# A change to a kernel

A Trainium2 kernel in raw Bass. Each change is traced through the code before it is run; then its result is given, and at the end why.

## The inputs

From the reference program:

~~~python
kernel_name = 'mk_recurrent_d1_jaxref_r4_1ce301'
~~~

The reference program's inputs, by name, type and shape:

~~~text
L0_attn_x: float32 [2, 2048, 256]
L0_attn_W_qkv: float32 [768, 256]
L0_attn_W_proj: float32 [256, 256]
L0_attn_b_proj: float32 [256]
L0_attn_ln_gamma: float32 [256]
L0_attn_ln_beta: float32 [256]
L0_attn_spatial_centers: float32 [256, 2]
L0_ffn_wqkv: float32 [2, 256, 1536]
L0_ffn_q_scale: float32 [2, 64]
L0_ffn_k_scale: float32 [2, 64]
L0_ffn_wo: float32 [2, 512, 256]
L0_ffn_ln_g: float32 [2, 256]
L0_ffn_ln_b: float32 [2, 256]
L0_ffn_w1: float32 [2, 256, 1364]
L0_ffn_b1: float32 [2, 1364]
L0_ffn_w2: float32 [2, 682, 256]
L0_ffn_b2: float32 [2, 256]
~~~

## The kernel

This version passes the check below. Parts that the changes do not touch are left out, as marked.

~~~python
from contextlib import ExitStack
import numpy as np
import concourse.bass as bass
from concourse import mybir
P = 128
F32 = mybir.dt.float32
BF16 = mybir.dt.bfloat16
ALU = mybir.AluOpType
ACT = mybir.ActivationFunctionType
AX = mybir.AxisListType
RMAX = bass.bass_isa.ReduceOp.max
BANK = 512
B, N, D = 2, 2048, 256
T = B * N
HEADS, HD = 16, 16
SCALE = float(HD) ** -0.5
PTS = 256
LN_EPS = 1e-5
CHUNK = 512
NCHUNK = T // CHUNK
JT = CHUNK // P
NMB = 2 * D // P
QC = N // CHUNK
KB = N // P
STEPS = B * QC * KB
GROUPS = B * QC
PARTS = 3
TERM_ROWS = 6 * HD
SHIFT_ROWS = 2
CT = 32
AUG = TERM_ROWS + SHIFT_ROWS
LEAD = KB + 5
MSTEP = 13
PRING = 16
SRING = 3
ST_USES = STEPS + GROUPS
PAIRS = STEPS // 2
PV_USES = KB // 4 * 2
PVH = GROUPS * PV_USES
VW = 32
LAYERS = 2
WINDOW = 128
NWIN = N // WINDOW
LH, LD = 8, 64
INNER = LH * LD
PAIR = P // LD
NPAIR = LH // PAIR
HID = int(D * 4 * 2 / 3)
HB = 6
HP = -(-HID // HB)
QK_SCALE = 8.0
NORM_MIN = 1e-12
MASKED = 1e25
ITEMS = LAYERS * B
DIST_MIN = 1e-6
BIAS_STRENGTH = 0.1
PV_PLAN = {9: (0, 0, 0), 11: (0, 0, 1), 13: (0, 4, 0), 15: (0, 4, 1),
           1: (-1, 8, 0), 3: (-1, 8, 1), 4: (-1, 12, 0), 6: (-1, 12, 1)}
HALF = CHUNK // 2
SUMS_STEP = 6
FIRST_STEP = 9
def build(nc, x, wqkT, wvT, wpT, b_proj, gamma, beta, centers, centersT, wqkv, qk_gain, qk_gain_swapped, rotary,
          wo, ln_gain, ln_bias, w1, b1, w2, b2, out):
    xT_dram = nc.dram_tensor("xT_scratch", (2, P, T), F32, kind="Internal").ap()
    q_dram = nc.dram_tensor("q_parts", (HEADS, PARTS * HD, T), BF16, kind="Internal").ap()
    k_dram = nc.dram_tensor("k_parts", (HEADS, PARTS * HD, T), BF16, kind="Internal").ap()
    res_dram = nc.dram_tensor("res_scratch", (T, D), F32, kind="Internal").ap()
    acc_dram = nc.dram_tensor("acc_scratch", (B, HEADS, P, N), F32, kind="Internal").ap()
    with ExitStack() as top:
        def sem(name):
            return top.enter_context(nc.semaphore(name))
        banks = top.enter_context(nc.psum_tensor("banks", [P, 8, BANK], F32))
        def keep(name, shape, dt):
            return top.enter_context(nc.sbuf_tensor(name, shape, dt))
        ident = keep("ident", [P, P], F32)
        identb = keep("identb", [P, P], BF16)
        wqkv_sb = keep("wqkv_sb", [P, LAYERS, 2, 3 * INNER], F32)
        w1_sb = keep("w1_sb", [P, LAYERS, 2, 2 * HB * HP], F32)
        w2_sb = keep("w2_sb", [HP, LAYERS, HB, D], F32)
        wp_sb = keep("wp_sb", [P, 2, D], F32)
        b1_sb = keep("b1_sb", [HP, LAYERS, 2 * HB], F32)
        b2_sb = keep("b2_sb", [P, LAYERS, 2], F32)
        lng_sb = keep("lng_sb", [P, LAYERS, 2], F32)
# ... lines 84 to 86 left out
        def sb(name, shape, dt):
            return early.enter_context(nc.sbuf_tensor(name, shape, dt))
# ... lines 89 to 101 left out
        x_in = phase1.enter_context(nc.sbuf_tensor("x_in", [P, 2, JT, D], F32))
        xn = phase1.enter_context(nc.sbuf_tensor("xn", [P, 2, JT, D], F32))
        xn2 = phase1.enter_context(nc.sbuf_tensor("xn2", [P, JT, D], F32))
        xnT = phase1.enter_context(nc.sbuf_tensor("xnT", [P, 2, 2, CHUNK], F32))
        stats = phase1.enter_context(nc.sbuf_tensor("stats", [P, JT, 6], F32))
        total = phase1.enter_context(nc.sbuf_tensor("total", [P, JT, 2], F32))
        between = phase1.enter_context(nc.sbuf_tensor("between", [P, JT], F32))
        mv = phase1.enter_context(nc.sbuf_tensor("mv", [P, 2, JT, 2], F32))
        rstd = phase1.enter_context(nc.sbuf_tensor("rstd", [P, 2, JT], F32))
        rest = phase1.enter_context(nc.sbuf_tensor("rest", [P, NMB, CHUNK], F32))
        parts = phase1.enter_context(nc.sbuf_tensor("parts", [P, NMB, PARTS, CHUNK], BF16))
# ... lines 113 to 123 left out
        def fb(name, shape, dt=F32):
            return late.enter_context(nc.sbuf_tensor(name, shape, dt))
# ... lines 126 to 145 left out
        turned = flat_pT[:, :, 0:2 * INNER].rearrange("p b (s e) -> p b s e", s=2)
        gated = flat_pT[0:HP, :, 0:HB * WINDOW].rearrange("p b (j t) -> p b j t", t=WINDOW)
        uT = flat_pT[0:HP, :, HB * WINDOW:2 * HB * WINDOW].rearrange("p b (j t) -> p b j t", t=WINDOW)
        oT = fb("oT", [P, B, NPAIR, WINDOW])
        fstats = fb("fstats", [P, B, 6])
        fmv = fb("fmv", [P, B, 2])
        hn = fb("hn", [P, B, D])
        hnT = fb("hnT", [P, B, 2, WINDOW])
        yT = fb("yT", [P, B, 2, WINDOW])
        heads_win = fb("heads_win", [P, B, 2, 2, 4, WINDOW])
# ... lines 156 to 213 left out
        final_in = [sem(f"final_in{b}") for b in range(B)]
        qk_ready = sem("qk_ready")
        v_ready = sem("v_ready")
        squares_done = sem("squares_done")
        norm_sums = sem("norm_sums")
        inv_norms = sem("inv_norms")
        q_crossed = sem("q_crossed")
        k_crossed = sem("k_crossed")
        k_added = sem("k_added")
        q_turned = sem("q_turned")
# ... lines 224 to 250 left out
        hnT_kept = sem("hnT_kept")
        w1_done = sem("w1_done")
        gelu_done = sem("gelu_done")
        u_ready = sem("u_ready")
# ... lines 255 to 274 left out
        def at(i, k, n=1, per=1):
            return i * (ITEMS * per) + (k * per + n)
        def parts_of(k):
            return (k // B) % LAYERS, k % B
        def lanes(b):
            return 4 * b
        def place(hh):
            return hh // 4 * 4 + hh % 2 * 2 + hh // 2 % 2
        def head_at(p):
            return p // 4 * 4 + p % 2 * 2 + p // 2 % 2
        def places(n):
            first = LH // 2 if n == 0 else 0
            return range(first, first + LH // 2)
        def is_final(k):
            return k % ITEMS >= ITEMS - B
        def final_of(i, k):
            return i * B + k % B
        def items(engine):
            yield 0, 0, True
            with engine.Fori(0, NWIN - 1) as i:
                for k in range(1, ITEMS + 1):
                    yield i, k, True
            for k in range(1, ITEMS):
                yield NWIN - 1, k, k < ITEMS - 1
# ... lines 299 to 305 left out
        NCONST = 5
        FF_WEIGHTS = 16 * 13
        @block.sync
        def _(sp):
# ... lines 310 to 329 left out
            with nc.sync.Fori(0, NCHUNK // 2) as it:
                for u in range(2):
# ... lines 332 to 340 left out
                    for mb in range(NMB):
# ... lines 342 to 344 left out
                        dst = (q_dram if mb < 2 else k_dram)[heads:heads + P // HD, :, bass.ds(token, CHUNK)]
                        for part in range(PARTS):
                            sp.dma_start(dst[:, part * HD:(part + 1) * HD, :], parts[:, mb, part]
                                         ).then_inc(parts_stored[mb], 16)
                    sp.wait_ge(res_ready, c + 1)
# ... lines 350 to 360 left out
            def load_aug(h, b):
                for dram, aug, first, single in ((q_dram, q_aug, 0, 0), (k_dram, k_aug, 1, 2)):
                    src = dram[bass.ds(h, 1), :, b * N:(b + 1) * N][0]
                    for row, part, n in ((0, first, 2), (2, single, 1), (3, 0, 3)):
                        sp.dma_start(aug[row * HD:(row + n) * HD, b, :],
                                     src[part * HD:(part + n) * HD]).then_inc(aug_loaded[b], 16)
            load_aug(0, 0)
            sp.dma_start(wqkv_sb[:], wqkv.rearrange("l (k p) e -> p l k e", p=P)).then_inc(ff_weights, 16)
            sp.dma_start(w1_sb[:], w1.rearrange("l (k p) e -> p l k e", p=P)).then_inc(ff_weights, 16)
            sp.dma_start(w2_sb[:], w2.rearrange("l (j p) e -> p l j e", p=HP)).then_inc(ff_weights, 16)
            sp.dma_start(wp_sb[:], wpT.rearrange("(k p) e -> p k e", p=P)).then_inc(ff_weights, 16)
            sp.dma_start(b1_sb[:], b1).then_inc(ff_weights, 16)
# ... lines 373 to 449 left out
        def _(pool):
# ... lines 451 to 512 left out
            def move(dst, src):
                shape = src.shape
                ones = one[:]
                while len(ones.shape) < len(shape):
                    ones = ones.unsqueeze(1)
                return nc.gpsimd.tensor_tensor(dst, src, ones.to_broadcast(shape), ALU.mult)
            def rotary_table(l):
                nc.gpsimd.tensor_tensor(tab[:, l], tables[:], gains[:, l], ALU.mult).then_inc(tab_ready, 1)
            def invert_norms(i, k, n):
                b = k % B
                norm = norms[:, b, n * LH:(n + 1) * LH]
                pool.wait_ge(norm_sums, at(i, k, 4 - n, 4))
                nc.gpsimd.tensor_tensor(norm, norm, half_power[:], ALU.pow).then_inc(inv_norms, 1)
            def carry_keys(i, k):
                l, b = parts_of(k)
                pool.wait_ge(scores_done, at(i, k, 2, 2))
                move(kT[:, l, b, :, 0:WINDOW], kT[:, l, b, :, WINDOW:]).then_inc(k_carried, 1)
            def widen_sums(i, k):
                b = k % B
                pool.wait_ge(inv_rows, at(i, k))
                nc.gpsimd.tensor_tensor(oT[:, b].rearrange("p j (r d) -> p (j r) d", d=LD),
                                        row_sums[:, b].unsqueeze(2).to_broadcast([P, LH, LD]),
                                        one[:].unsqueeze(1).to_broadcast([P, LH, LD]), ALU.mult).then_inc(widened, 1)
            def invert_deviation(i, k):
                b = k % B
                pool.wait_ge(var_done, at(i, k))
                nc.gpsimd.tensor_tensor(fmv[:, b, 1:2], fmv[:, b, 1:2], half_power[:, 0:1],
                                        ALU.pow).then_inc(rstd_done, 1)
            def carry_inputs(i, k):
                l, b = parts_of(k)
                pool.wait_ge(x1_ready, at(i, k))
                move(xT[:, l, b, :, 0:1], xT[:, l, b, :, WINDOW:]).then_inc(x_carried, 1)
            def carry_values(i, k):
                l, b = parts_of(k)
                pool.wait_ge(o_done, at(i, k))
                move(vw[:, l, b, 0], vw[:, l, b, 1]).then_inc(v_carried, 1)
            def carry_hidden(i, k):
                l, b = parts_of(k)
                pool.wait_ge(h_done, at(i, k))
                move(x1T[:, l, b, :, 0:1], x1T[:, l, b, :, WINDOW:]).then_inc(x1_carried, 1)
            def next_table(i, k):
                pool.wait_ge(k_crossed, at(i, k + 1))
                pool.wait_ge(tables_in, i * 16 + (16 * (k // ITEMS) + 32))
                rotary_table(k // B % LAYERS)
            def add_heads(i, k):
                b = k % B
                f = final_of(i, k) + B * (k // ITEMS)
                parts4 = heads_win[:, b].rearrange("p s f g t -> p (s f) g t")
                pool.wait_ge(heads_in[b], i * 256 + (256 * (k // ITEMS) + 256))
                nc.gpsimd.tensor_tensor(parts4[:, :, 0:2], parts4[:, :, 0:2], parts4[:, :, 2:4], ALU.add
                                        ).then_inc(heads_step, 1)
                pool.wait_ge(heads_step, f + 1)
                nc.gpsimd.tensor_tensor(parts4[:, :, 0], parts4[:, :, 0], parts4[:, :, 1], ALU.add
                                        ).then_inc(heads_added, 1)
            def gate_branch(i, k):
                b, f = k % B, final_of(i, k)
                pool.wait_ge(tanh_done, f + 1)
                nc.gpsimd.tensor_tensor(silu[:, b], silu[:, b], one[:].to_broadcast([P, D]), ALU.add
                                        ).then_inc(result_step, 1)
                pool.wait_ge(y_kept, f + (1 + B))
                pool.wait_ge(result_step, f * 3 + 1)
                nc.gpsimd.tensor_tensor(silu[:, b], silu[:, b], y_tok[:, b], ALU.mult).then_inc(result_step, 1)
                pool.wait_ge(sum_ready, f + (1 + B))
                pool.wait_ge(result_step, f * 3 + 2)
                nc.gpsimd.tensor_tensor(s_win[:, b], s_win[:, b], silu[:, b], ALU.mult).then_inc(result_step, 1)
                pool.wait_ge(result_step, f * 3 + 3)
                nc.gpsimd.tensor_tensor(s_win[:, b], s_win[:, b], x_win[:, b], ALU.add).then_inc(result_ready, 1)
            pool.wait_ge(tables_in, 16)
            for l in range(LAYERS):
                rotary_table(l)
            invert_norms(0, 0, 1)
            invert_norms(0, 0, 0)
            carry_keys(0, 0)
            for i, k, more in items(nc.gpsimd):
                widen_sums(i, k)
                if more:
                    invert_norms(i, k + 1, 1)
                invert_deviation(i, k)
                carry_inputs(i, k)
                if more:
                    invert_norms(i, k + 1, 0)
                if not is_final(k):
                    add_heads(i, k)
                carry_hidden(i, k)
                carry_values(i, k)
                if k > 0 and is_final(k - 1):
                    gate_branch(i, k - 1)
                if k % B == 0 and more:
                    next_table(i, k)
                if more:
                    carry_keys(i, k + 1)
                if k == ITEMS - B:
                    pool.wait_ge(peaks_done, at(i, k + 1, 2, 2))
                    move(mask[:, 0:WINDOW], mask_prev[:]).then_inc(mask_set, 1)
            gate_branch(NWIN - 1, ITEMS - 1)
        @block.scalar
        def _(act):
            act.wait_ge(dist_step, 5)
            nc.scalar.activation(dist[:], dist[:], ACT.Sqrt).then_inc(dist_sqrt, 1)
            nc.scalar.sem_inc(xnT_ready, 1)
            nc.scalar.sem_inc(v_saved, 1)
            def root(c, n):
                act.wait_ge(ln_var[n], c + 1)
                nc.scalar.activation(rstd[:, n], mv[:, n, :, 1], ACT.Sqrt).then_inc(ln_sqrt[n], 1)
            def keep_xT(c, u):
                act.wait_ge(xT_done, c + 2)
# ... lines 619 to 668 left out
                        save_sums(h, group - 1)
            act.wait_ge(acc_saved, HEADS * GROUPS + 1)
            act.wait_ge(prob_ready, HEADS * STEPS + (FIRST_STEP + 1))
            act.wait_ge(shift_saved, HEADS * GROUPS + 1)
            nc.scalar.sem_inc(phase2_end, 1)
            act.wait_ge(phase2_end, 4)
            act.wait_ge(ff_const, 12)
            act.wait_ge(ff_weights, FF_WEIGHTS)
            nc.scalar.sem_inc(y_kept, B)
            def square(i, k, n):
                b = k % B
                act.wait_ge(qk_ready, at(i, k, n + 1, 2))
                nc.scalar.activation(squares[:, b, n], banks[:, lanes(b) + n, :], ACT.Square).then_inc(squares_done, 1)
            def keep_v(i, k):
                l, b = parts_of(k)
                act.wait_ge(v_ready, at(i, k))
                act.wait_ge(v_carried, at(i, k))
                nc.scalar.copy(vw[:, l, b, 1], banks[:, lanes(b) + 2, :]).then_inc(v_kept, 1)
            def keep_q(i, k):
                b = k % B
                act.wait_ge(qT_done, at(i, k))
                nc.scalar.copy(qT[:, b], banks[:, lanes(b) + 3, :]).then_inc(qT_kept, 1)
            def keep_k(i, k):
                l, b = parts_of(k)
                act.wait_ge(kT_done, at(i, k))
                act.wait_ge(k_carried, at(i, k))
                nc.scalar.copy(kT[:, l, b, :, WINDOW:],
                               banks[:, lanes(b), :].rearrange("p (j t) -> p j t", t=WINDOW)).then_inc(kT_kept, 1)
            def exponentials(i, k, n):
                b = k % B
                act.wait_ge(peaks_done, at(i, k, n + 1, 2))
                for p in places(n):
                    last = nc.scalar.activation(masked[:, b, p, :], masked[:, b, p, :], ACT.Exp,
                                                bias=npeak[:, b, p:p + 1], scale=-1.0,
                                                accum_out=row_sums[:, b, head_at(p):head_at(p) + 1])
                last.then_inc(exp_done, 1)
            def keep_probs(i, k, n):
                b = k % B
                act.wait_ge(pT_done, at(i, k, n + 1, 2))
                first = places(n)[0]
                nc.scalar.copy(pT[:, b, first:first + LH // 2],
                               banks[:, lanes(b) + first // 2:lanes(b) + first // 2 + 2, :]).then_inc(pT_kept, 1)
            def keep_spread(i, k):
                b = k % B
                act.wait_ge(spread_done, at(i, k))
                nc.scalar.copy(oT[:, b], banks[:, lanes(b) + 2, :]).then_inc(spread_kept, 1)
            def keep_normed(i, k):
                l, b = parts_of(k)
                act.wait_ge(hnT_done, at(i, k))
                for f in range(2):
                    last = nc.scalar.activation(hnT[:, b, f], banks[:, lanes(b) + 3, D + f * P:D + (f + 1) * P],
                                                ACT.Identity, bias=lnb_sb[:, l, f:f + 1],
                                                scale=lng_sb[:, l, f:f + 1])
                last.then_inc(hnT_kept, 1)
            def gelu(i, k):
                l, b = parts_of(k)
                for j in range(HB):
                    if j % 4 == 0:
                        act.wait_ge(w1_done, at(i, k, j // 4 + 1, 4))
                    last = nc.scalar.activation(gated[:, b, j], banks[0:HP, lanes(b) + j // 4,
                                                                      (j % 4) * P:(j % 4 + 1) * P],
                                                ACT.Gelu, bias=b1_sb[:, l, HB + j:HB + j + 1])
                    if j == 3:
                        last.then_inc(gelu_done, 1)
                last.then_inc(gelu_done, 1)
            def keep_branch(i, k):
                b = k % B
                act.wait_ge(y_done, final_of(i, k) + 1)
                nc.scalar.activation(silu[:, b], banks[:, lanes(b) + 2, 0:D], ACT.Tanh, scale=0.5).then_inc(tanh_done, 1)
                nc.scalar.mul(y_tok[:, b], banks[:, lanes(b) + 2, 0:D], 0.5).then_inc(y_kept, 1)
            for n in range(2):
                square(0, 0, n)
            keep_v(0, 0)
            keep_k(0, 0)
            keep_q(0, 0)
            exponentials(0, 0, 0)
            for i, k, more in items(nc.scalar):
                exponentials(i, k, 1)
                keep_probs(i, k, 0)
                keep_probs(i, k, 1)
                if more:
                    square(i, k + 1, 0)
                if k > 0 and is_final(k - 1):
                    keep_branch(i, k - 1)
                if more:
                    square(i, k + 1, 1)
                keep_spread(i, k)
                if more:
                    keep_v(i, k + 1)
                    keep_k(i, k + 1)
                    keep_q(i, k + 1)
                keep_normed(i, k)
                if more:
                    exponentials(i, k + 1, 0)
                gelu(i, k)
            keep_branch(NWIN - 1, ITEMS - 1)
        @block.vector
        def _(dve):
            dve.wait_ge(dist_in, 16 * 5)
            for kb in range(3):
                nc.vector.tensor_scalar(dist[:, kb, :], crow[:, 0, :], ccol[:, kb, 0:1], None, ALU.subtract)
                last = nc.vector.tensor_scalar(dtmp[:, kb, :], crow[:, 1, :], ccol[:, kb, 1:2], None, ALU.subtract)
# ... lines 771 to 864 left out
                        split_max(h * GROUPS, tile // KB)
            dve.wait_ge(smax_read, HEADS * PAIRS + ((FIRST_STEP + LEAD) // 2 + 2))
            nc.vector.sem_inc(phase2_end, 1)
            dve.wait_ge(phase2_end, 4)
            dve.wait_ge(ff_const, 12)
            dve.wait_ge(ff_weights, FF_WEIGHTS)
            nc.vector.sem_inc(sum_ready, B)
            nc.vector.sem_inc(x2_ready, B)
            H2 = LD // 2
            def cross(i, k, n, crossed_done):
                l, b = parts_of(k)
                if n == 0:
                    dve.wait_ge(tab_ready, i * LAYERS + (LAYERS * (k // ITEMS) + l + 1))
                dve.wait_ge(qk_ready, at(i, k, n + 1, 2))
                qk = banks[:, lanes(b) + n, :].rearrange("p (h d) -> p h d", d=LD)
                cos, sin = tab[:, l, 2 * n, :], tab[:, l, 2 * n + 1, :]
                cr = crossed[:, b, n].rearrange("p (h d) -> p h d", d=LD)
                nc.vector.tensor_tensor(turned[:, b, n].rearrange("p (h d) -> p h d", d=LD), qk,
                                        cos.unsqueeze(1).to_broadcast([P, LH, LD]), ALU.mult)
                for half in range(2):
                    o = slice(half * H2, (half + 1) * H2)
                    s_ = slice((1 - half) * H2, (2 - half) * H2)
                    last = nc.vector.tensor_tensor(cr[:, :, o], qk[:, :, s_],
                                                   sin[:, o].unsqueeze(1).to_broadcast([P, LH, H2]), ALU.mult)
                last.then_inc(crossed_done, 1)
            def turn_q(i, k):
                b = k % B
                dve.wait_ge(q_crossed, at(i, k))
                nc.vector.tensor_tensor(turned[:, b, 0], turned[:, b, 0], crossed[:, b, 0], ALU.add).then_inc(q_turned, 1)
            def turn_k(i, k):
                b = k % B
                dve.wait_ge(k_crossed, at(i, k))
                nc.vector.tensor_tensor(turned[:, b, 1], turned[:, b, 1], crossed[:, b, 1], ALU.add).then_inc(k_added, 1)
                dve.wait_ge(k_added, at(i, k))
                dve.wait_ge(inv_norms, at(i, k, 1, 2))
                t8 = turned[:, b, 1].rearrange("p (h d) -> p h d", d=LD)
                nc.vector.tensor_tensor(t8, t8, norms[:, b, LH:].unsqueeze(2).to_broadcast([P, LH, LD]),
                                        ALU.mult).then_inc(k_turned, 1)
            def sum_squares(i, k, n):
                b = k % B
                dve.wait_ge(squares_done, at(i, k, n + 1, 2))
                nc.vector.tensor_reduce(norms[:, b, n * LH:(n + 1) * LH],
                                        squares[:, b, n].rearrange("p (h d) -> p h d", d=LD), AX.X,
                                        ALU.add).then_inc(norm_sums, 1)
            def bound_norms(i, k, n):
                b = k % B
                norm = norms[:, b, n * LH:(n + 1) * LH]
                dve.wait_ge(norm_sums, at(i, k, 2, 4))
                nc.vector.tensor_scalar(norm, norm, NORM_MIN * NORM_MIN, 1.0 if n else QK_SCALE ** -2, ALU.max,
                                        ALU.mult).then_inc(norm_sums, 1)
            def largest(i, k, n):
                b = k % B
                dve.wait_ge(scores_done, at(i, k, n + 1, 2))
                if n == 0:
                    dve.wait_ge(inv_norms, at(i, k, 2, 2))
                    dve.wait_ge(mask_set, i + (k // ITEMS + 1))
                nc.vector.sem_inc(scores_seen, 1)
                for p in places(n):
                    col = (p % 2) * 2 * WINDOW
                    last = nc.vector.tensor_tensor_reduce(
                        masked[:, b, p, :], banks[:, lanes(b) + p // 2, col:col + 2 * WINDOW], mask[:],
                        norms[:, b, head_at(p):head_at(p) + 1], 3e38, ALU.add, ALU.min, npeak[:, b, p:p + 1])
                last.then_inc(peaks_done, 1)
            def invert_rows(i, k):
                b = k % B
                dve.wait_ge(exp_done, at(i, k, 2, 2))
                nc.vector.reciprocal(row_sums[:, b], row_sums[:, b]).then_inc(inv_rows, 1)
            def scale_o(i, k):
                b = k % B
                dve.wait_ge(spread_kept, at(i, k))
                dve.wait_ge(o_done, at(i, k))
                nc.vector.tensor_tensor(oT[:, b], banks[:, lanes(b), :].rearrange("p (j t) -> p j t", t=WINDOW),
                                        oT[:, b], ALU.mult).then_inc(o_kept, 1)
            def add_attention(i, k):
                l, b = parts_of(k)
                dve.wait_ge(wo_done, at(i, k))
                dve.wait_ge(x1_carried, at(i, k))
                nc.vector.tensor_tensor(x1T[:, l, b, :, 1:], banks[:, lanes(b) + 1, 0:D]
                                        .rearrange("p (f t) -> p f t", t=WINDOW), xT[:, l, b, :, 1:],
                                        ALU.add).then_inc(x1_ready, 1)
# ... lines 945 to 949 left out
                dve.wait_ge(norm_step, at(i, k, 1, 2))
                nc.vector.sem_inc(stats_seen, 1)
                nc.vector.bn_aggr(fmv[:, b], fstats[:, b]).then_inc(norm_step, 1)
                dve.wait_ge(norm_step, at(i, k, 2, 2))
                nc.vector.tensor_scalar(fmv[:, b, 1:2], fmv[:, b, 1:2], LN_EPS, None, ALU.add).then_inc(var_done, 1)
                dve.wait_ge(rstd_done, at(i, k))
                nc.vector.tensor_scalar(hn[:, b], h_tok, fmv[:, b, 0:1], fmv[:, b, 1:2],
                                        ALU.subtract, ALU.mult).then_inc(hn_ready, 1)
            def gate(i, k, part):
                l, b = parts_of(k)
                dve.wait_ge(gelu_done, at(i, k, part + 1, 2))
                dve.wait_ge(w1_done, at(i, k, part + 3, 4))
                for j in range(4 * part, min(4 * part + 4, HB)):
                    last = nc.vector.scalar_tensor_tensor(
                        uT[:, b, j], banks[0:HP, lanes(b) + 2 + j // 4, (j % 4) * P:(j % 4 + 1) * P],
                        b1_sb[:, l, j:j + 1], gated[:, b, j], ALU.add, ALU.mult)
                last.then_inc(u_ready, 1)
            def add_hidden(i, k):
                l, b = parts_of(k)
                dve.wait_ge(w2_done, at(i, k))
                if l < LAYERS - 1:
                    dve.wait_ge(x_carried, at(i, k + B))
                    dst = xT[:, l + 1, b, :, 1:]
# ... lines 973 to 979 left out
            def invert_heads(i, k):
                b = k % B
                dve.wait_ge(heads_added, final_of(i, k) + 1)
                inverse = heads_win[:, b, 1, :, 0, :]
                nc.vector.reciprocal(inverse, inverse).then_inc(heads_inv, 1)
            def scale_heads(i, k):
                b = k % B
                dve.wait_ge(heads_inv, final_of(i, k) + 1)
                dve.wait_ge(proj_done, final_of(i, k) + 1)
                nc.vector.tensor_tensor(heads_T[:, b], heads_win[:, b, 0, :, 0, :], heads_win[:, b, 1, :, 0, :],
                                        ALU.mult).then_inc(heads_ready, 1)
            def add_first(i, k):
                b = k % B
                dve.wait_ge(proj_done, final_of(i, k) + (1 + B))
                dve.wait_ge(final_in[b], i * 32 + 32)
                nc.vector.tensor_tensor(s_win[:, b], banks[:, lanes(b) + 3, 0:D], res_win[:, b],
                                        ALU.add).then_inc(sum_ready, 1)
            sum_squares(0, 0, 0)
            cross(0, 0, 0, q_crossed)
            sum_squares(0, 0, 1)
            cross(0, 0, 1, k_crossed)
            bound_norms(0, 0, 1)
            turn_q(0, 0)
            turn_k(0, 0)
            bound_norms(0, 0, 0)
            for n in range(2):
                largest(0, 0, n)
            for i, k, more in items(nc.vector):
                invert_rows(i, k)
                if more:
                    sum_squares(i, k + 1, 0)
                    cross(i, k + 1, 0, q_crossed)
                    sum_squares(i, k + 1, 1)
                    cross(i, k + 1, 1, k_crossed)
                    bound_norms(i, k + 1, 1)
                scale_o(i, k)
                if more:
                    turn_q(i, k + 1)
                    turn_k(i, k + 1)
                add_attention(i, k)
                normalise(i, k)
                if more:
                    bound_norms(i, k + 1, 0)
                    largest(i, k + 1, 0)
                if is_final(k):
                    invert_heads(i, k)
                if more:
                    largest(i, k + 1, 1)
                gate(i, k, 0)
                gate(i, k, 1)
                if is_final(k):
                    scale_heads(i, k)
                add_hidden(i, k)
                if is_final(k):
                    add_first(i, k)
        @block.tensor
        def _(pe):
            pe.wait_ge(pool_const, 2)
            pe.wait_ge(consts_in, 16 * NCONST)
            nc.tensor.sem_inc(xT_done, 1)
            nc.tensor.sem_inc(v_done, 1)
            def transpose_x(c, u):
                pe.wait_ge(xn_ready, c + 1)
                for k in range(2):
# ... lines 1044 to 1099 left out
            def scores_to_exp(h, first_step, step):
# ... lines 1101 to 1111 left out
                last.then_inc(st_ready, 1)
            def weighted(h, group, first, half):
                b = group // QC
                if first == 0 and half == 0:
                    pe.wait_ge(acc_saved, h * GROUPS + (group + 1))
                    pe.wait_ge(v_copied, h * 2 + (3 + b))
                if half == 0:
                    if group % QC == 0 and first == 0:
                        pe.wait_ge(bias_done, h * 6 + (b * 3 + 3))
                    pe.wait_ge(prob_ready, h * STEPS + (group * KB + first + 5))
                cols = slice(half * HALF, (half + 1) * HALF)
                for g in range(4):
                    last = nc.tensor.matmul(banks[CT * g:CT * g + VW, 3, cols], v_cur[:, b, first + g, :],
                                            probs[:, (group * KB + first + g) % PRING, cols],
                                            start=(first == 0 and half == 0), stop=(first == KB - 4),
                                            skip_group_check=True)
                last.then_inc(pv_done, 1)
# ... lines 1129 to 1135 left out
            for h, steps in turns(nc.tensor):
                first_step = steps[0]
                for step in steps:
# ... lines 1139 to 1146 left out
                    max_tile(h * PAIRS, tile)
                    ago, first, half = PV_PLAN.get(kb, (-2 * GROUPS, 0, 0))
                    if group + ago >= 0:
                        weighted(h, group + ago, first, half)
                    if step == first_step:
                        scores_to_exp(h, first_step, step)
                    if kb == MSTEP:
                        shift_rows(h, first_step, group + 1, use_of(step) + 1)
            pe.wait_ge(pv_done, HEADS * PVH + 1)
            pe.wait_ge(prob_ready, HEADS * STEPS + (FIRST_STEP + 1))
            nc.tensor.sem_inc(phase2_end, 1)
            pe.wait_ge(phase2_end, 4)
            pe.wait_ge(ff_const, 12)
            pe.wait_ge(ff_weights, FF_WEIGHTS)
            def project(i, k, n):
                l, b = parts_of(k)
                if n == 0:
                    if l == 0:
                        pe.wait_ge(x_window[b], i * 16 + (16 * (k // ITEMS) + 16))
                    pe.wait_ge(x2_ready, at(i, k))
                for f in range(2):
                    last = nc.tensor.matmul(banks[:, lanes(b) + n, :], xT[:, l, b, f, 1 - f:1 - f + WINDOW],
                                            wqkv_sb[:, l, f, n * INNER:(n + 1) * INNER],
                                            start=(f == 0), stop=(f == 1))
                last.then_inc(qk_ready, 1)
            def project_v(i, k):
                l, b = parts_of(k)
                if l == 0:
                    pe.wait_ge(y_kept, final_of(i, k) + (B * (k // ITEMS) + 1))
                for f in range(2):
                    last = nc.tensor.matmul(banks[:, lanes(b) + 2, :], xT[:, l, b, f, 1 - f:1 - f + WINDOW],
                                            wqkv_sb[:, l, f, 2 * INNER:], start=(f == 0), stop=(f == 1))
                last.then_inc(v_ready, 1)
            def transpose_q(i, k):
                l, b = parts_of(k)
                pe.wait_ge(q_turned, at(i, k))
                if l == 0:
                    pe.wait_ge(sum_ready, final_of(i, k) + (B * (k // ITEMS) + 1))
                for j in range(NPAIR):
                    last = nc.tensor.transpose(banks[:, lanes(b) + 3, j * P:(j + 1) * P],
                                               turned[:, b, 0, j * P:(j + 1) * P], ident[:])
                last.then_inc(qT_done, 1)
            def transpose_k(i, k):
                b = k % B
                pe.wait_ge(k_turned, at(i, k))
                for j in range(NPAIR):
                    last = nc.tensor.transpose(banks[:, lanes(b), j * P:(j + 1) * P],
                                               turned[:, b, 1, j * P:(j + 1) * P], ident[:])
                last.then_inc(kT_done, 1)
            def scores(i, k, n):
                l, b = parts_of(k)
                if n == 0:
                    pe.wait_ge(v_kept, at(i, k))
                    pe.wait_ge(kT_kept, at(i, k))
                    pe.wait_ge(qT_kept, at(i, k))
                for j in range(NPAIR // 2):
                    for r in range(PAIR):
                        p = places(n)[j + r * (NPAIR // 2)]
                        rows = slice(r * LD, (r + 1) * LD)
                        col = (p % 2) * 2 * WINDOW
                        last = nc.tensor.matmul(banks[:, lanes(b) + p // 2, col:col + 2 * WINDOW],
                                                qT[rows, b, head_at(p) // 2, :], kT[rows, l, b, head_at(p) // 2, :],
                                                start=True, stop=True)
                last.then_inc(scores_done, 1)
            def transpose_probs(i, k, n):
                b = k % B
                pe.wait_ge(exp_done, at(i, k, n + 1, 2))
                for p in places(n):
                    for c in range(2):
                        col = ((p % 2) * 2 + c) * P
                        last = nc.tensor.transpose(banks[:, lanes(b) + p // 2, col:col + P],
                                                   masked[:, b, p, c * P:(c + 1) * P], ident[:])
                last.then_inc(pT_done, 1)
            def spread_sums(i, k):
                b = k % B
                pe.wait_ge(widened, at(i, k))
                pe.wait_ge(pT_kept, at(i, k, 2, 2))
                for j in range(NPAIR):
                    last = nc.tensor.transpose(banks[:, lanes(b) + 2, j * P:(j + 1) * P],
                                               oT[:, b, j, :], ident[:])
                last.then_inc(spread_done, 1)
# ... lines 1228 to 1237 left out
            def project_o(i, k):
                l, b = parts_of(k)
                pe.wait_ge(o_kept, at(i, k))
                for f in range(2):
                    for j in range(NPAIR):
                        last = nc.tensor.matmul(banks[:, lanes(b) + 1, f * P:(f + 1) * P],
                                                wo_sb[:, l, j, f * P:(f + 1) * P], oT[:, b, j, :],
                                                start=(j == 0), stop=(j == NPAIR - 1))
                last.then_inc(wo_done, 1)
            def transpose_h(i, k):
                l, b = parts_of(k)
                pe.wait_ge(x1_ready, at(i, k))
                for f in range(2):
                    last = nc.tensor.transpose(banks[:, lanes(b) + 3, f * P:(f + 1) * P],
                                               x1T[:, l, b, f, 1 - f:1 - f + WINDOW], ident[:])
                last.then_inc(h_done, 1)
            def transpose_normed(i, k):
                b = k % B
                pe.wait_ge(hn_ready, at(i, k))
                for f in range(2):
                    last = nc.tensor.transpose(banks[:, lanes(b) + 3, D + f * P:D + (f + 1) * P],
                                               hn[:, b, f * P:(f + 1) * P], ident[:])
                last.then_inc(hnT_done, 1)
            def hidden(i, k):
                l, b = parts_of(k)
                pe.wait_ge(hnT_kept, at(i, k))
                for bank, part in ((0, 1), (2, 0)):
                    for j in range(HB):
                        for f in range(2):
                            col = (part * HB + j) * HP
                            last = nc.tensor.matmul(
                                banks[0:HP, lanes(b) + bank + j // 4, (j % 4) * P:(j % 4 + 1) * P],
                                w1_sb[:, l, f, col:col + HP], hnT[:, b, f, :], start=(f == 0), stop=(f == 1))
                        if (j + 1) % 4 == 0 or j == HB - 1:
                            last.then_inc(w1_done, 1)
            def project_hidden(i, k):
                l, b = parts_of(k)
                for j in range(HB):
                    if j % 4 == 0:
                        pe.wait_ge(u_ready, at(i, k, j // 4 + 1, 2))
                    for f in range(2):
                        last = nc.tensor.matmul(banks[:, lanes(b), f * P:(f + 1) * P],
                                                w2_sb[:, l, j, f * P:(f + 1) * P], uT[:, b, j, :],
                                                start=(j == 0 and f == 0), stop=(j == HB - 1 and f == 1))
                last.then_inc(w2_done, 1)
            def project_heads(i, k):
                b = k % B
                pe.wait_ge(heads_ready, final_of(i, k) + 1)
                for f in range(2):
                    last = nc.tensor.matmul(banks[:, lanes(b) + 3, 0:D], heads_T[:, b, f, :], wp_sb[:, f, :],
                                            start=(f == 0), stop=(f == 1))
                last.then_inc(proj_done, 1)
            def transpose_y(i, k):
                b = k % B
                pe.wait_ge(x2_ready, at(i, k + B))
                for f in range(2):
                    last = nc.tensor.transpose(banks[:, lanes(b) + 2, f * P:(f + 1) * P], yT[:, b, f, :], ident[:])
                last.then_inc(y_done, 1)
            nc.tensor.sem_inc(proj_done, B)
            for n in range(2):
                project(0, 0, n)
            project_v(0, 0)
            transpose_k(0, 0)
            transpose_q(0, 0)
            for n in range(2):
                scores(0, 0, n)
            transpose_probs(0, 0, 0)
            for i, k, more in items(nc.tensor):
                transpose_probs(i, k, 1)
                if more:
                    for n in range(2):
                        project(i, k + 1, n)
                spread_sums(i, k)
                weighted_values(i, k)
                if more:
                    project_v(i, k + 1)
                project_o(i, k)
                if more:
                    transpose_k(i, k + 1)
                transpose_h(i, k)
                if more:
                    transpose_q(i, k + 1)
                    scores(i, k + 1, 0)
                transpose_normed(i, k)
                if more:
                    scores(i, k + 1, 1)
                hidden(i, k)
                if more:
                    transpose_probs(i, k + 1, 0)
                project_hidden(i, k)
                if is_final(k):
                    project_heads(i, k)
                    transpose_y(i, k)
_INS = {
    "x": lambda i: i["L0_attn_x"],
    "wqkT": lambda i: i["L0_attn_W_qkv"][:2 * D].T,
    "wvT": lambda i: i["L0_attn_W_qkv"][2 * D:].T,
    "wpT": lambda i: i["L0_attn_W_proj"].T,
    "b_proj": lambda i: i["L0_attn_b_proj"],
    "gamma": lambda i: i["L0_attn_ln_gamma"],
    "beta": lambda i: i["L0_attn_ln_beta"],
# ... lines 1339 to 1347 left out
    "w1": lambda i: pad_hidden(i["L0_ffn_w1"], 2),
    "b1": lambda i: by_block(pad_hidden(i["L0_ffn_b1"], 1), 2 * HB, HP),
    "w2": lambda i: pad_hidden(i["L0_ffn_w2"], 1),
    "b2": lambda i: by_block(i["L0_ffn_b2"], 2, P),
# ... lines 1352 to 1365 left out
def swapped(a):
    return np.concatenate([a[..., LD // 2:], a[..., :LD // 2]], axis=-1)
def by_block(a, blocks, size):
    return a.reshape(a.shape[0], blocks, size).transpose(2, 0, 1)
def pad_hidden(a, axis):
    halves = np.split(a, a.shape[axis] // HID, axis=axis)
    width = [(0, 0)] * a.ndim
    width[axis] = (0, HB * HP - HID)
    return np.concatenate([np.pad(p, width) for p in halves], axis=axis)
def kernel(**inputs):
# ... lines 1376 to 1381 left out
    for name, lay in _INS.items():
        a = _np.ascontiguousarray(lay(inputs))
        arrays[f"in_{name}"] = a
        args.append(nc.dram_tensor(f"in_{name}", a.shape, _mybir.dt.from_np(a.dtype), kind="ExternalInput").ap())
    out = nc.dram_tensor("out_0", (B, N, D), F32, kind="ExternalOutput").ap()
# ... lines 1387 to 1390 left out
~~~

## The check

Each version is built for the chip and then run in the instruction-level simulator with its race detector on. The run must end, and the outputs must be finite and agree with the reference within bounds. A version can fail by a data race, a semaphore race, a deadlock, NaN or inf, wrong values, a read of memory that it has not written, or a refusal by the build. The simulator fills memory that was never written with NaN and refuses most reads of bytes that still belong to an earlier tile.

## Change 1, to the kernel above

~~~diff
--- before.py
+++ after.py
@@ -521,7 +521,7 @@
             def invert_norms(i, k, n):
                 b = k % B
                 norm = norms[:, b, n * LH:(n + 1) * LH]
-                pool.wait_ge(norm_sums, at(i, k, 4 - n, 4))
+                pool.wait_ge(norm_sums, at(i, k, 4 - 2 * n, 4))
                 nc.gpsimd.tensor_tensor(norm, norm, half_power[:], ALU.pow).then_inc(inv_norms, 1)
             def carry_keys(i, k):
                 l, b = parts_of(k)
@@ -551,7 +551,7 @@
                 pool.wait_ge(h_done, at(i, k))
                 move(x1T[:, l, b, :, 0:1], x1T[:, l, b, :, WINDOW:]).then_inc(x1_carried, 1)
             def next_table(i, k):
-                pool.wait_ge(k_crossed, at(i, k + 1))
+                pool.wait_ge(q_crossed, at(i, k + 1))
                 pool.wait_ge(tables_in, i * 16 + (16 * (k // ITEMS) + 32))
                 rotary_table(k // B % LAYERS)
             def add_heads(i, k):
@@ -587,23 +587,22 @@
                 widen_sums(i, k)
                 if more:
                     invert_norms(i, k + 1, 1)
+                    invert_norms(i, k + 1, 0)
                 invert_deviation(i, k)
-                carry_inputs(i, k)
-                if more:
-                    invert_norms(i, k + 1, 0)
-                if not is_final(k):
-                    add_heads(i, k)
-                carry_hidden(i, k)
-                carry_values(i, k)
                 if k > 0 and is_final(k - 1):
                     gate_branch(i, k - 1)
                 if k % B == 0 and more:
                     next_table(i, k)
+                carry_inputs(i, k)
+                carry_hidden(i, k)
+                carry_values(i, k)
                 if more:
                     carry_keys(i, k + 1)
                 if k == ITEMS - B:
                     pool.wait_ge(peaks_done, at(i, k + 1, 2, 2))
                     move(mask[:, 0:WINDOW], mask_prev[:]).then_inc(mask_set, 1)
+                if not is_final(k):
+                    add_heads(i, k)
             gate_branch(NWIN - 1, ITEMS - 1)
         @block.scalar
         def _(act):
@@ -677,7 +676,7 @@
             nc.scalar.sem_inc(y_kept, B)
             def square(i, k, n):
                 b = k % B
-                act.wait_ge(qk_ready, at(i, k, n + 1, 2))
+                act.wait_ge(qk_ready, at(i, k, 2 - n, 2))
                 nc.scalar.activation(squares[:, b, n], banks[:, lanes(b) + n, :], ACT.Square).then_inc(squares_done, 1)
             def keep_v(i, k):
                 l, b = parts_of(k)
@@ -724,7 +723,7 @@
                 l, b = parts_of(k)
                 for j in range(HB):
                     if j % 4 == 0:
-                        act.wait_ge(w1_done, at(i, k, j // 4 + 1, 4))
+                        act.wait_ge(w1_done, at(i, k, j // 4 + 2, 4))
                     last = nc.scalar.activation(gated[:, b, j], banks[0:HP, lanes(b) + j // 4,
                                                                       (j % 4) * P:(j % 4 + 1) * P],
                                                 ACT.Gelu, bias=b1_sb[:, l, HB + j:HB + j + 1])
@@ -736,27 +735,26 @@
                 act.wait_ge(y_done, final_of(i, k) + 1)
                 nc.scalar.activation(silu[:, b], banks[:, lanes(b) + 2, 0:D], ACT.Tanh, scale=0.5).then_inc(tanh_done, 1)
                 nc.scalar.mul(y_tok[:, b], banks[:, lanes(b) + 2, 0:D], 0.5).then_inc(y_kept, 1)
-            for n in range(2):
+            for n in (1, 0):
                 square(0, 0, n)
             keep_v(0, 0)
+            keep_q(0, 0)
             keep_k(0, 0)
-            keep_q(0, 0)
             exponentials(0, 0, 0)
             for i, k, more in items(nc.scalar):
                 exponentials(i, k, 1)
                 keep_probs(i, k, 0)
                 keep_probs(i, k, 1)
                 if more:
-                    square(i, k + 1, 0)
+                    square(i, k + 1, 1)
+                keep_spread(i, k)
                 if k > 0 and is_final(k - 1):
                     keep_branch(i, k - 1)
                 if more:
-                    square(i, k + 1, 1)
-                keep_spread(i, k)
-                if more:
+                    square(i, k + 1, 0)
                     keep_v(i, k + 1)
+                    keep_q(i, k + 1)
                     keep_k(i, k + 1)
-                    keep_q(i, k + 1)
                 keep_normed(i, k)
                 if more:
                     exponentials(i, k + 1, 0)
@@ -873,9 +871,9 @@
             H2 = LD // 2
             def cross(i, k, n, crossed_done):
                 l, b = parts_of(k)
-                if n == 0:
+                if n == 1:
                     dve.wait_ge(tab_ready, i * LAYERS + (LAYERS * (k // ITEMS) + l + 1))
-                dve.wait_ge(qk_ready, at(i, k, n + 1, 2))
+                dve.wait_ge(qk_ready, at(i, k, 2 - n, 2))
                 qk = banks[:, lanes(b) + n, :].rearrange("p (h d) -> p h d", d=LD)
                 cos, sin = tab[:, l, 2 * n, :], tab[:, l, 2 * n + 1, :]
                 cr = crossed[:, b, n].rearrange("p (h d) -> p h d", d=LD)
@@ -902,14 +900,14 @@
                                         ALU.mult).then_inc(k_turned, 1)
             def sum_squares(i, k, n):
                 b = k % B
-                dve.wait_ge(squares_done, at(i, k, n + 1, 2))
+                dve.wait_ge(squares_done, at(i, k, 2 - n, 2))
                 nc.vector.tensor_reduce(norms[:, b, n * LH:(n + 1) * LH],
                                         squares[:, b, n].rearrange("p (h d) -> p h d", d=LD), AX.X,
                                         ALU.add).then_inc(norm_sums, 1)
             def bound_norms(i, k, n):
                 b = k % B
                 norm = norms[:, b, n * LH:(n + 1) * LH]
-                dve.wait_ge(norm_sums, at(i, k, 2, 4))
+                dve.wait_ge(norm_sums, at(i, k, 3 - 2 * n, 4))
                 nc.vector.tensor_scalar(norm, norm, NORM_MIN * NORM_MIN, 1.0 if n else QK_SCALE ** -2, ALU.max,
                                         ALU.mult).then_inc(norm_sums, 1)
             def largest(i, k, n):
@@ -958,7 +956,7 @@
             def gate(i, k, part):
                 l, b = parts_of(k)
                 dve.wait_ge(gelu_done, at(i, k, part + 1, 2))
-                dve.wait_ge(w1_done, at(i, k, part + 3, 4))
+                dve.wait_ge(w1_done, at(i, k, 3 * part + 1, 4))
                 for j in range(4 * part, min(4 * part + 4, HB)):
                     last = nc.vector.scalar_tensor_tensor(
                         uT[:, b, j], banks[0:HP, lanes(b) + 2 + j // 4, (j % 4) * P:(j % 4 + 1) * P],
@@ -994,41 +992,40 @@
                 dve.wait_ge(final_in[b], i * 32 + 32)
                 nc.vector.tensor_tensor(s_win[:, b], banks[:, lanes(b) + 3, 0:D], res_win[:, b],
                                         ALU.add).then_inc(sum_ready, 1)
+            sum_squares(0, 0, 1)
+            bound_norms(0, 0, 1)
+            cross(0, 0, 1, k_crossed)
+            turn_k(0, 0)
+            cross(0, 0, 0, q_crossed)
             sum_squares(0, 0, 0)
-            cross(0, 0, 0, q_crossed)
-            sum_squares(0, 0, 1)
-            cross(0, 0, 1, k_crossed)
-            bound_norms(0, 0, 1)
             turn_q(0, 0)
-            turn_k(0, 0)
             bound_norms(0, 0, 0)
             for n in range(2):
                 largest(0, 0, n)
             for i, k, more in items(nc.vector):
                 invert_rows(i, k)
                 if more:
-                    sum_squares(i, k + 1, 0)
-                    cross(i, k + 1, 0, q_crossed)
                     sum_squares(i, k + 1, 1)
+                    bound_norms(i, k + 1, 1)
                     cross(i, k + 1, 1, k_crossed)
-                    bound_norms(i, k + 1, 1)
                 scale_o(i, k)
                 if more:
+                    turn_k(i, k + 1)
+                    cross(i, k + 1, 0, q_crossed)
+                    sum_squares(i, k + 1, 0)
                     turn_q(i, k + 1)
-                    turn_k(i, k + 1)
+                    bound_norms(i, k + 1, 0)
                 add_attention(i, k)
                 normalise(i, k)
                 if more:
-                    bound_norms(i, k + 1, 0)
-                    largest(i, k + 1, 0)
+                    for n in range(2):
+                        largest(i, k + 1, n)
                 if is_final(k):
                     invert_heads(i, k)
-                if more:
-                    largest(i, k + 1, 1)
                 gate(i, k, 0)
-                gate(i, k, 1)
                 if is_final(k):
                     scale_heads(i, k)
+                gate(i, k, 1)
                 add_hidden(i, k)
                 if is_final(k):
                     add_first(i, k)
@@ -1160,7 +1157,7 @@
             pe.wait_ge(ff_weights, FF_WEIGHTS)
             def project(i, k, n):
                 l, b = parts_of(k)
-                if n == 0:
+                if n == 1:
                     if l == 0:
                         pe.wait_ge(x_window[b], i * 16 + (16 * (k // ITEMS) + 16))
                     pe.wait_ge(x2_ready, at(i, k))
@@ -1258,18 +1255,16 @@
                     last = nc.tensor.transpose(banks[:, lanes(b) + 3, D + f * P:D + (f + 1) * P],
                                                hn[:, b, f * P:(f + 1) * P], ident[:])
                 last.then_inc(hnT_done, 1)
-            def hidden(i, k):
+            def hidden(i, k, bank, part, first, last_j):
                 l, b = parts_of(k)
                 pe.wait_ge(hnT_kept, at(i, k))
-                for bank, part in ((0, 1), (2, 0)):
-                    for j in range(HB):
-                        for f in range(2):
-                            col = (part * HB + j) * HP
-                            last = nc.tensor.matmul(
-                                banks[0:HP, lanes(b) + bank + j // 4, (j % 4) * P:(j % 4 + 1) * P],
-                                w1_sb[:, l, f, col:col + HP], hnT[:, b, f, :], start=(f == 0), stop=(f == 1))
-                        if (j + 1) % 4 == 0 or j == HB - 1:
-                            last.then_inc(w1_done, 1)
+                for j in range(first, last_j):
+                    for f in range(2):
+                        col = (part * HB + j) * HP
+                        last = nc.tensor.matmul(
+                            banks[0:HP, lanes(b) + bank + j // 4, (j % 4) * P:(j % 4 + 1) * P],
+                            w1_sb[:, l, f, col:col + HP], hnT[:, b, f, :], start=(f == 0), stop=(f == 1))
+                last.then_inc(w1_done, 1)
             def project_hidden(i, k):
                 l, b = parts_of(k)
                 for j in range(HB):
@@ -1294,36 +1289,39 @@
                     last = nc.tensor.transpose(banks[:, lanes(b) + 2, f * P:(f + 1) * P], yT[:, b, f, :], ident[:])
                 last.then_inc(y_done, 1)
             nc.tensor.sem_inc(proj_done, B)
-            for n in range(2):
+            for n in (1, 0):
                 project(0, 0, n)
             project_v(0, 0)
+            transpose_q(0, 0)
             transpose_k(0, 0)
-            transpose_q(0, 0)
             for n in range(2):
                 scores(0, 0, n)
             transpose_probs(0, 0, 0)
             for i, k, more in items(nc.tensor):
                 transpose_probs(i, k, 1)
                 if more:
-                    for n in range(2):
-                        project(i, k + 1, n)
+                    project(i, k + 1, 1)
                 spread_sums(i, k)
                 weighted_values(i, k)
                 if more:
-                    project_v(i, k + 1)
+                    project(i, k + 1, 0)
                 project_o(i, k)
                 if more:
-                    transpose_k(i, k + 1)
+                    project_v(i, k + 1)
+                    transpose_q(i, k + 1)
                 transpose_h(i, k)
                 if more:
-                    transpose_q(i, k + 1)
+                    transpose_k(i, k + 1)
                     scores(i, k + 1, 0)
                 transpose_normed(i, k)
                 if more:
                     scores(i, k + 1, 1)
-                hidden(i, k)
+                hidden(i, k, 2, 0, 0, 4)
+                hidden(i, k, 0, 1, 0, 4)
+                hidden(i, k, 0, 1, 4, HB)
                 if more:
                     transpose_probs(i, k + 1, 0)
+                hidden(i, k, 2, 0, 4, HB)
                 project_hidden(i, k)
                 if is_final(k):
                     project_heads(i, k)
~~~

### Trace

1. The hunks, in order.
 - Pool `invert_norms`: the wait on `norm_sums` becomes 4-2n.
 - Pool `next_table`: waits on `q_crossed` instead of `k_crossed`.
 - Pool loop: `invert_norms(k+1, 0)` moves up. `gate_branch` and `next_table` go ahead of the carries, and `add_heads` goes last.
 - Scalar `square`: waits on `qk_ready` at 2-n. `gelu` waits on `w1_done` one higher.
 - Scalar order: square 1 before square 0, `keep_spread` and `keep_branch` between them, `keep_q` before `keep_k`.
 - Vector `cross`: the `tab_ready` wait moves to n=1, with `qk_ready` at 2-n. `sum_squares` uses 2-n, `bound_norms` 3-2n, and `gate` waits on `w1_done` at 3*part+1.
 - Vector order: K first, then Q, with `cross(…, 0)` ahead of `sum_squares(…, 0)`. Both `largest` calls are adjacent, and `scale_heads` sits between the gates.
 - Tensor `project`: the entry waits move to n=1. `hidden` is split into four calls.
 - Tensor order: project 1, project 0, project_v; transpose_q before transpose_k.

2. `norm_sums` counts. Vector adds sum 1, bound 1, sum 0, bound 0, giving 1, 2, 3, 4 for item 0. `bound_norms` waits 1 for n=1 and 3 for n=0. Pool waits 2 for n=1 and 4 for n=0. The middle item (i=1, k=2) has base 16+8=24, so the waits are 25, 26, 27, 28. All match their producers. `inv_norms` rises n=1 then n=0, and `turn_k` asks for the first.

3. `qk_ready` and `squares_done`. Project 1 adds the first and project 0 the second; 2-n gives 1 for n=1 and 2 for n=0. Scalar squares in the same order, so `sum_squares` also matches.

4. `w1_done` counts. The four calls are bank+2 (j 0..3) as 1, bank+0 (j 0..3) as 2, bank+1 (j 4,5) as 3, and bank+3 (j 4,5) as 4. `gelu` waits 2 and 3. `gate` waits 1 and 4, plus `gelu_done` 1 and 2. Every read follows its write. Bank+3 still held the normed transpose; `hnT_kept` and `hn_ready` precede the write.

5. Can `transpose_k` overwrite Q while it is being read? It writes `banks[:, lanes(b), …]`, which is Q's projection, and its own wait is `k_turned`, which now precedes `cross(…, 0)`. But `transpose_q` is issued earlier on the tensor engine and waits on `q_turned`. `turn_q` waits on `q_crossed` and follows `sum_squares(…, 0)`, whose wait was `squares_done` 2. Both readers of bank 0 are therefore finished. `pe.wait_ge(q_turned, at(i, k))` closes it.

6. Is `project(…, 1)` safe as the first writer of item k+1? It takes over the `x2_ready` wait. For k=4 at i=0 the wait is 5, against the initial 2 plus items 0, 1 and 2. `add_hidden(2)` waited on `w2_done`, which lies behind `u_ready` and `gelu_done`, so banks 0 and 1 of that batch are free. `project_v` still waits on `y_kept`, and `transpose_q` on `sum_ready`.

7. `tab` rewrite. `next_table(0, 0)` rewrites `tab[:, 0]` after `q_crossed` reaches 2. `cross(…, 0)` is now the later cross, and `turn_k` already waited on `k_crossed` before it. Both crosses' reads are finished. Item 4 waits on `tab_ready` 3, which is that rewrite.

8. Deadlock search over body k. Vector reaches `scale_o(k)` after cross 1 of k+1, which needs only project 1, and that precedes `spread_sums`. `turn_k` needs Pool's first inversion, placed after `widen_sums`. Cross 0 needs project 0, which follows `weighted_values(k)` and does not need `o_kept`. Scalar's square 0 follows `keep_spread(k)` and `keep_branch(k-1)`, whose producers belong to earlier tensor work. Pool's second inversion needs bound 0, ahead of `add_attention(k)`, so `invert_deviation(k)` is reachable. `hidden(2, 0, 4, HB)` follows `transpose_probs(k+1, 0)`, which needs `exponentials(k+1, 0)`, which Scalar issues before `gelu(k)`. No cycle appears in printed lines. The sync lines of `load_window` and `load_heads`, and part of `weighted_values`, are left out, so Pool's new order against sync cannot be followed.

9. Head path. `invert_heads` for k=2 needs `add_heads` from Pool body 0, and k=3 needs body 1; both are earlier bodies. `project_heads` writes bank+3 after the `u_ready` waits in `project_hidden`, so gate 1 has finished reading that bank. `scale_heads` touches SBUF only.

10. The `flat_pT` aliases. `turned` covers 0:1024, `gated` 0:768 and `uT` 768:1536 of each batch. Cross 1 of item k+2 writes 512:1024 after Vector waited on `w2_done` in `add_hidden(k)`. The tensor engine has then finished reading `uT`.

11. Who else reads Q's PSUM bank during cross 0? Vector executes `cross(0, 0, 0, q_crossed)` and only then `sum_squares(0, 0, 0)`. Cross 0 waits on `qk_ready` at 2 and reads `banks[:, 0, :]`. Scalar's `square(0, 0, 0)` also waits on `qk_ready` at 2 and reads `banks[:, 0, :]`. Does an earlier Vector wait cover the square? `sum_squares(0, 0, 1)` waits on `squares_done` 1, which is bank 1's square. `turn_k` waits on `k_crossed`, `k_added` and `inv_norms` 1, all on the K side. The wait on `squares_done` 2 comes after cross 0. In the other direction, Scalar waits on nothing from cross 0 before the square.

12. The same in the loop: for k+1=1, both readers use bank 4 after `qk_ready` 4. `spread_kept(k)`, awaited by `scale_o(k)`, precedes Scalar's square 0 in Scalar's order, so it does not order it either. Before the change each `cross` stood behind its own `sum_squares`, so the square of that bank had completed. For n=1 that is still so.

13. What do two reads do? The PSUM page of the Trainium skill says ScalarE and VectorE may not access one bank and quadrant at the same time, reads against reads included, and that this raises `PSUM_COLLISION` with wrong data in the readers. Both operands span all 128 partitions and the same 512 columns. The pair is unordered on every schedule, though actual overlap depends on timing.

14. Weighing. Counts, overwrites and printed cycles close. The remaining fault is the unordered Scalar and Vector pair on bank `lanes(b)`, present already in the first item. The forecast is a PSUM bank conflict reported as a data race. The doubts are whether the detector flags a pair of reads, and the unseen sync order.

Verdict before the run: it fails with a data race (chance of passing: 32 in 100).

### Result

The version failed with a data race.

~~~text
PsumBankConflict: PSUM bank conflict (core 0): DVE READ(banks) and the earlier Activation READ(banks) both use PSUM bank 0, partitions 0-31, and nothing orders them: the earlier instruction is Activation instruction #2416 and engine DVE is only synchronized with Activation instructions through #2415.
Prior Instruction I-2109 : ACT Activation wait:S[qk_ready]>=2 out=[dt.float32@masked_set:[[4096, 128], [1, 512]]] in=[dt.float32@banks_set:[[4096, 128], [1, 512]], 0, 1, 0] func=ActivationFunctionType.Square  update:S[squares_done]++1
Current Instruction I-3189 : DVE TensorTensor wait:S[qk_ready]>=2 out=[dt.float32@pT_set:[[4096, 128], [1, 512]]] in=[dt.float32@banks_set:[[4096, 128], [1, 512]], dt.float32@tab_set:[[512, 128], [0, 8], [1, 64]]] op=AluOpType.mult 
  F
~~~

## Trying a fix

Step 11 found it: Activation #2416, I-2109, is `square(0, 0, 0)`; DVE I-3189 is the first multiply of `cross(0, 0, 0, q_crossed)`. Both wait on `qk_ready` 2. DVE knew only #2415, `square(0, 0, 1)`. Step 12 names the loop twin. Both `sum_squares` calls need to lead.

~~~diff
--- before.py
+++ after.py
@@ -997,6 +997,6 @@
             cross(0, 0, 1, k_crossed)
             turn_k(0, 0)
+            sum_squares(0, 0, 0)
             cross(0, 0, 0, q_crossed)
-            sum_squares(0, 0, 0)
             turn_q(0, 0)
             bound_norms(0, 0, 0)
@@ -1012,6 +1012,6 @@
                 if more:
                     turn_k(i, k + 1)
+                    sum_squares(i, k + 1, 0)
                     cross(i, k + 1, 0, q_crossed)
-                    sum_squares(i, k + 1, 0)
                     turn_q(i, k + 1)
                     bound_norms(i, k + 1, 0)
~~~

The wait on `squares_done` 2 now precedes every read of Q's bank by `cross`. The order of `norm_sums` increments stays sum 1, bound 1, sum 0, bound 0, so no count moves. The longer wait closes no cycle: square 0 needs only `keep_spread(k)` and `keep_branch(k-1)`, whose producers come earlier. The remaining risk is a fault behind this first one, in Pool's new order against the left-out sync waits. A pass is likely. Chance of passing: 83 in 100.

The patched version passed the check.

The pass confirms the order of the two reads, in the simulator, the patched version not having been run on a chip. It cures the fault by taking back one swap of the change and gives up the overlap of Q's cross with Scalar's square, which the bank rule forbids anyway. The forecast's "square 0 needs only" is too narrow: it also waits on `qk_ready` from `project(…, 0)`. That wait closes no printed cycle.

## Why change 1 failed

The deciding rule is in the PSUM page of the Trainium skill: two engines may not use one bank and quadrant at once, reads against reads included. A shared wait on `qk_ready` orders each reader after the matmul, not one after the other. Before the change `sum_squares` stood ahead of its `cross`, so its `squares_done` wait protected the cross as well. By that page, a chip on which the reads overlap raises `PSUM_COLLISION`. Whether they overlap there is not run.

The trace in hindsight. The forecast before the change was right. Steps 11 to 13 decided it, and they hold. One detail of step 8 is false: cross 1 of k+1 does not need only project 1. It also waits on `tab_ready`, and `sum_squares(…, 1)` ahead of it in Vector's order waits on Scalar's square of that bank. Neither depends on `scale_o(k)`, so step 8's finding of no printed cycle there stands. The result settles the doubt whether the detector flags two reads. It does not itself settle the left-out sync order noted in step 8; the patched version's pass does so for the simulator. Step 6 leaned on `x2_ready` increments in the left-out part of `add_hidden`, and step 4's `hn_ready` claim on the left-out start of `normalise`.

To carry over. When a reorder moves one engine's read of a PSUM bank ahead of the wait that followed another engine's read of that bank in the same quadrant, check that some remaining wait orders the two reads; sharing the producer's semaphore does not.
